# A change to a kernel

A Trainium2 kernel in raw Bass. Each change is traced through the code before it is run; then its result is given, and at the end why.

## The inputs

From the reference program:

~~~python
kernel_name = 'mk_decoder_preln_d4_seqx_r8_0f6668'
~~~

The reference program's inputs, by name, type and shape:

~~~text
x: float32 [64, 64, 128]
ctx_1024: float32 [64, 64, 128]
L0_attn_Wq: float32 [128, 128]
L0_attn_Wk: float32 [128, 128]
L0_attn_Wv: float32 [128, 128]
L0_attn_Wo: float32 [128, 128]
L0_attn_lq1: float32 [8]
L0_attn_lk1: float32 [8]
L0_attn_lq2: float32 [8]
L0_attn_lk2: float32 [8]
L0_attn_ln_g: float32 [16]
L0_attn_ln_b: float32 [16]
L0_ffn_q_node_w: float32 [15, 128]
L0_ffn_q_node_b: float32 [15]
L0_ffn_q_w1: float32 [16, 128, 64]
L0_ffn_q_b1: float32 [16, 64]
L0_ffn_q_w2: float32 [16, 64, 128]
L0_ffn_q_b2: float32 [16, 128]
L0_ffn_k_node_w: float32 [15, 128]
L0_ffn_k_node_b: float32 [15]
L0_ffn_k_w1: float32 [16, 128, 64]
L0_ffn_k_b1: float32 [16, 64]
L0_ffn_k_w2: float32 [16, 64, 128]
L0_ffn_k_b2: float32 [16, 128]
L0_ffn_v_node_w: float32 [15, 128]
L0_ffn_v_node_b: float32 [15]
L0_ffn_v_w1: float32 [16, 128, 64]
L0_ffn_v_b1: float32 [16, 64]
L0_ffn_v_w2: float32 [16, 64, 128]
L0_ffn_v_b2: float32 [16, 128]
L1_attn_Wqkv: float32 [128, 384]
L1_attn_bqkv: float32 [384]
L1_attn_Wout: float32 [128, 128]
L1_attn_bout: float32 [128]
L1_xattn_q_w: float32 [128, 128]
L1_xattn_k_w: float32 [128, 128]
L1_xattn_norm_w: float32 [128]
L1_xattn_gate_w: float32 [128, 128]
L1_xattn_gate_b: float32 [128]
L1_ffn_gate_w: float32 [128, 8]
L1_ffn_gate_b: float32 [8]
L1_ffn_sh_w1: float32 [128, 512]
L1_ffn_sh_b1: float32 [512]
L1_ffn_sh_w2: float32 [512, 128]
L1_ffn_sh_b2: float32 [128]
L1_ffn_ew1: float32 [8, 128, 512]
L1_ffn_eb1: float32 [8, 512]
L1_ffn_ew2: float32 [8, 512, 128]
L1_ffn_eb2: float32 [8, 128]
L2_attn_attention_mask: int32 [4, 512]
L2_attn_Wq: float32 [128, 128]
L2_attn_bq: float32 [128]
L2_attn_Wqa: float32 [128, 128]
L2_attn_bqa: float32 [128]
L2_attn_Wk: float32 [128, 128]
L2_attn_bk: float32 [128]
L2_attn_Wka: float32 [128, 128]
L2_attn_bka: float32 [128]
L2_attn_Wv: float32 [128, 128]
L2_attn_bv: float32 [128]
L2_attn_gamma: float32 [128]
L2_attn_beta: float32 [128]
L2_xattn_wq: float32 [128, 128]
L2_xattn_bq: float32 [128]
L2_xattn_wk: float32 [128, 128]
L2_xattn_bk: float32 [128]
L2_xattn_wv: float32 [128, 128]
L2_xattn_bv: float32 [128]
L2_xattn_wo: float32 [128, 128]
L2_xattn_bo: float32 [128]
L2_ffn_W1: float32 [512, 128]
L2_ffn_b1: float32 [512]
L2_ffn_W2: float32 [128, 512]
L2_ffn_b2: float32 [128]
L3_attn_Wq: float32 [128, 128]
L3_attn_bq: float32 [128]
L3_attn_Wk: float32 [128, 128]
L3_attn_bk: float32 [128]
L3_attn_Wv: float32 [128, 128]
L3_attn_bv: float32 [128]
L3_attn_Wo: float32 [128, 128]
L3_attn_bo: float32 [128]
L3_attn_gamma: float32 [128]
L3_attn_beta: float32 [128]
L3_attn_rel_bias: float32 [16, 32, 32]
L3_xattn_wq: float32 [4, 32, 32]
L3_xattn_wk: float32 [4, 32, 32]
L3_xattn_wv: float32 [4, 32, 32]
L3_xattn_bq: float32 [128]
L3_xattn_bk: float32 [128]
L3_xattn_bv: float32 [128]
L3_ffn_wr: float32 [8, 128]
L3_ffn_w1: float32 [8, 128, 512]
L3_ffn_b1: float32 [8, 512]
L3_ffn_w2: float32 [8, 512, 128]
L3_ffn_b2: float32 [8, 128]
~~~

## The kernel

This version passes the check below. Parts that the changes do not touch are left out, as marked.

~~~python
from contextlib import ExitStack
import concourse.bass as bass
from concourse import mybir
F32 = mybir.dt.float32
BF16 = mybir.dt.bfloat16
ALU = mybir.AluOpType
ACT = mybir.ActivationFunctionType
AX = mybir.AxisListType
P = 128
NB, SL = 64, 64
NT = NB * SL // P
GT = 4
NG = NT // GT
# ... lines 14 to 26 left out
class Signal:
    def __init__(self, sem, per):
        self.sem, self.per = sem, per
    def after(self, g, k=None):
        return g * self.per + (self.per if k is None else k)
class Chain:
    def __init__(self, sem, per):
        self.sem, self.per, self.k, self.base = sem, per, 0, 0
# ... lines 35 to 44 left out
        self.sem, self.k, self.dyn = sem, 0, 0
# ... lines 46 to 92 left out
class Norm:
    LINKS = 3
    def __init__(self, ph, tag="ln", width=1, out=None):
# ... lines 96 to 99 left out
        self.xn = out if out is not None else ph.sb(f"{tag}_xn", [P, GT, P])
# ... lines 101 to 174 left out
class Router:
    AHEAD = 2
    def __init__(self, nc, k, d, tag, shared):
# ... lines 178 to 190 left out
        self.cnt, self.before = ph.sb("cnt", [P, NBAT, E]), ph.sb("before", [P, NBAT + 1, BT, E], BF16)
# ... lines 192 to 214 left out
        self.slot_ready, self.scattered = c("slot_ready"), c("scattered", 16)
# ... lines 216 to 241 left out
    def scatter(self, pool, b, choices=(0, 1)):
# ... lines 243 to 248 left out
        for c in choices:
            u = 2 * b + c
            if u:
                pool.wait_ge(self.scattered.sem, self.scattered.after(self.BT * u - 1))
            for j in range(self.BT):
                at = self.slot[:, c, self.BT * b + j:self.BT * b + j + 1]
                pool.indirect_dma_start(out=k.slots[tag][:, :], out_offset=bass.IndirectOffsetOnAxis(ap=at, axis=0),
                                        in_=self.pay(b)[:, c, j, :], in_offset=None).then_inc(self.scattered.sem, 16)
    def link(self, v, ins, fill=None):
        ins.then_inc(self.links.sem, 1)
        self.links.k += 1
        if fill is not None:
# ... lines 261 to 382 left out
    def turn_x(self, pe, b, n, free):
        if free is not None:
# ... lines 385 to 415 left out
def attention(nc, k, d, tag, q, kk, vv, o=None, kv="self", width=8, qb=None, kb=None, vb=None,
# ... lines 417 to 438 left out
    attT = ph.sb("attT", [P, GT, P]) if o is not None else None
# ... lines 440 to 490 left out
    finishing = o is not None
    first_head = 0 if diff else 4
    block = nc.Block()
    with block:
# ... lines 495 to 517 left out
        def _(pool):
# ... lines 519 to 544 left out
            def bias_x(g):
                if ob is not None:
# ... lines 547 to 574 left out
        def _(v):
# ... lines 576 to 608 left out
            def take_v(n, other):
# ... lines 610 to 613 left out
                for seq in range(2):
# ... lines 615 to 621 left out
                    if vb is None:
# ... lines 623 to 643 left out
            def update(g):
# ... lines 645 to 649 left out
                if ob is not None:
# ... lines 651 to 785 left out
        def _(act):
# ... lines 787 to 806 left out
            def take_q(n):
                act.wait_ge(q_product.sem, q_product.after(n))
                if qb is None:
# ... lines 810 to 812 left out
            def take_k(n):
# ... lines 814 to 818 left out
                if kb is None:
# ... lines 820 to 1036 left out
def warping(nc, k, d, tag):
# ... lines 1038 to 1081 left out
    with nc.Block() as block:
        @block.sync
        def _(sp):
# ... lines 1085 to 1090 left out
            for n, (lo, hi) in enumerate(batches):
# ... lines 1092 to 1213 left out
        def _(act):
# ... lines 1215 to 1239 left out
            def stage_memory(g):
                if g >= 2:
                    act.wait_ge(k.projected[g % 2], 16 * len(jobs) * (g // 2))
                for n, (name, turned, bias) in enumerate(jobs):
                    act.wait_ge(projected.sem, projected.after(g, n + 1))
                    dst = stage[:, g % 2, n, :]
                    if bias is None:
# ... lines 1247 to 1250 left out
                for n, (name, turned, bias) in enumerate(jobs):
                    act.dma_start(k.memory[name][:, GN * g:GN * g + GN], stage[:, g % 2, n, :]).then_inc(k.projected[g % 2], 16)
            for g in range(NG):
                take_factors(g)
                square_sums(g)
                for n, (lo, hi) in enumerate(batches):
# ... lines 1257 to 1267 left out
        def _(pe):
# ... lines 1269 to 1307 left out
            def project_memory(g):
# ... lines 1309 to 1311 left out
                for n, (name, turned, bias) in enumerate(jobs):
# ... lines 1313 to 1330 left out
                    turn_memory(g + 1)
                project_memory(g)
            pe.wait_ge(followed.sem, SL)
            pe.wait_ge(staged.sem, staged.after(NG - 1))
            for a in range(2):
                for c in range(2):
                    last = pe.matmul(bounds[64 * c:64 * c + 64, a, :], C[:, a:a + SL], k.ident[0:NB, c:NB:2], start=True, stop=True)
            last.then_inc(limits.sem, 1)
            for g in range(NG):
                align(g)
    ph.close()
def trees(nc, k, d, tag):
    ph = Phase(nc, tag)
    NC, LV, LH = 8, 16, 64
    BT, NBAT = 8, NT // 8
    NTL = NT + LV - 1
    NQ = (NTL + 3) // 4
    RW_, RXS = 16, 5
    SCALE = float(P) ** -0.5
    WR = d["f0_leaf"].shape[1]
    nodes, nodeb = ph.sb("nodes", [P, 45]), ph.sb("nodeb", [P, 45])
    b1, b2 = ph.sb("b1", [P, NC]), ph.sb("b2", [32, P])
    leaf = ph.sb("leaf", [32, NC, P], mybir.dt.uint16)
    tri, ones = ph.sb("tri", [P, P], BF16), ph.sb("ones", [P, P], BF16)
    trif = ph.sb("trif", [P, P])
    lim, jt = ph.sb("lim", [P, NT]), ph.sb("jt", [P, NTL])
    stats, mv = ph.sb("stats", [P, NT, 6]), ph.sb("mv", [P, NT, 2])
    var, rstd, nmr = ph.sb("var", [P, NT]), ph.sb("rstd", [P, NT]), ph.sb("nmr", [P, NT])
    xn = ph.sb("xn", [P, NT, P])
    got_v = xn
    sc = ph.sb("sc", [P, BT * 3, 15])
    gy, gn = ph.sb("gy", [P, BT * 3, 15]), ph.sb("gn", [P, BT * 3, 15])
    s1, s2, s3 = ph.sb("s1", [P, BT * 3, 2]), ph.sb("s2", [P, BT * 3, 4]), ph.sb("s3", [P, BT, 3, 8])
    selq, selkv = ph.sb("selq", [P, NBAT, BT, 32]), ph.sb("selkv", [P, NT, 2, LV], BF16)
    cnt, before = ph.sb("cnt", [P, 2 * LV]), ph.sb("before", [P, NBAT + 1, BT, 2 * LV], BF16)
    places = ph.sb("places", [P, NT, 2, LV])
    total, tiles = ph.sb("total", [P, 2 * LV]), ph.sb("tiles", [P, 2, LV])
    ends, base, zz = ph.sb("ends", [P, 2, LV]), ph.sb("base", [P, 2, LV]), ph.sb("zz", [P, LV])
    more, past = ph.sb("more", [P, 2 * LV, NT], BF16), ph.sb("past", [P, 2, NTL, LV], BF16)
    who, table = ph.sb("who", [P, 2, NTL]), ph.sb("table", [P, 2, NTL], mybir.dt.int32)
    slotf, slot = ph.sb("slotf", [P, 2, NT]), ph.sb("slot", [P, 2, NT], mybir.dt.uint32)
    selneg = ph.sb("selneg", [32, NG, GN], BF16)
    h = ph.sb("h", [P, 2, GN])
    xs, xsT = ph.sb("xs", [P, RXS, 4, P]), ph.sb("xsT", [P, 2, GN])
    wt = ph.sb("wt", [P, RW_, WR])
    hs, ys = ph.sb("hs", [LH + 1, 2, GN]), ph.sb("ys", [P, 2, 4, P])
    got_k = ph.sb("got_k", [P, 2, GT, P])
    e, mx, rs = ph.sb("e", [P, GT, SL]), ph.sb("mx", [P, GT]), ph.sb("rs", [P, NG, GT])
    ebd = ph.sb("ebd", [P, 2, GT, P])
    qT = k.moe[:, 0:NB * SL].rearrange("p (g n) -> p g n", g=NG)
    kT = k.moe[:, NB * SL:2 * NB * SL].rearrange("p (g n) -> p g n", g=NG)
    selT, eT = kT[0:32, :, :], qT
    w1 = k.f0w[:, 0:1024].rearrange("p (c n) -> p c n", c=NC)
    w2 = k.f0w[:, 3072:4096].rearrange("p (c n) -> p c n", c=NC)
    H, Y, PJ, SC = ph.ps("H", [P, 2, 512]), ph.ps("Y", [P, 512]), ph.ps("PJ", [P, 512]), ph.ps("SC", [P, 512])
    XT, HS, YS = ph.ps("XT", [P, 512]), ph.ps("HS", [P, 512]), ph.ps("YS", [P, 512])
    slots, out_rows = k.leaf_slots, k.leaf_out
    def xT(g):
        lo = 1024 + 512 * g if g < 4 else 4096 + 512 * (g - 4)
        return k.f0w[:, lo:lo + 512]
    def turned(g):
        return (PJ[:, :], Y[:, :], H[:, 0, :], H[:, 1, :])[g % 4]
    def quad(j):
        return min(4, NTL - 4 * j)
    setup_in, ones_made, cleared, consts = ph.counter("setup_in"), ph.counter("ones_made"), ph.counter("cleared"), ph.counter("consts")
    var_ready, rstd_ready, nmr_ready, xn_ready = (ph.counter(n) for n in ("var_ready", "rstd_ready", "nmr_ready", "xn_ready"))
    x_turned, xT_ready, node_scores, scored = (ph.counter(n) for n in ("x_turned", "xT_ready", "node_scores", "scored"))
    sel_ready, sel_turned, selT_ready, selneg_ready = (ph.counter(n) for n in ("sel_ready", "sel_turned", "selT_ready", "selneg_ready"))
    before_ready, placed, places_taken, counted = (ph.counter(n) for n in ("before_ready", "placed", "places_taken", "counted"))
    table_ready, slot_ready, scattered = ph.counter("table_ready"), ph.counter("slot_ready"), [ph.counter(f"scattered{r}", 16) for r in range(2)]
    hidden, h_ready, tree_out, q_taken = ph.counter("hidden"), ph.counter("h_ready"), ph.counter("tree_out"), ph.counter("q_taken")
    wt_in = [ph.counter(f"wt_in{i}", 16) for i in range(RW_)]
    xs_in = [ph.counter(f"xs_in{i}", 16) for i in range(RXS)]
    xs_turned, xsT_ready, hs_out, hs_ready = (ph.counter(n) for n in ("xs_turned", "xsT_ready", "hs_out", "hs_ready"))
    ys_out, ys_ready = ph.counter("ys_out"), ph.counter("ys_ready")
    stored = [ph.counter(f"stored{i}", 16) for i in range(2)]
    k_in = [ph.counter(f"k_in{i}", 16 * GT) for i in range(2)]
    v_in = [ph.counter(f"v_in{g}", 16 * GT) for g in range(NG)]
    k_turned, kT_ready, scores, shifted, weights = (ph.counter(n) for n in ("k_turned", "kT_ready", "scores", "shifted", "weights"))
    w_turned, wT_ready, sums, values, x_updated = (ph.counter(n) for n in ("w_turned", "wT_ready", "sums", "values", "x_updated"))
# ... lines 1411 to 1424 stand in the diff
        @block.sync
        def _(sp):
            for dst, src in ((nodes[:, :], d["f0_nodes"]), (nodeb[:, :], d["f0_nodeb"]), (b1[:, :], d["f0_b1"][:, 0:NC]),
                             (b2[:, :], d["f0_b2"][0:32, 0:P]), (flat(leaf[:, :, :]), d["leaf"][0:32, 0:NC * P]),
                             (trif[:, :], d["tri_all"]), (lim[:, :], d["lim128"]), (jt[:, :], d["jt47"])):
                sp.dma_start(dst, src).then_inc(setup_in.sem, 16)
            def load_weights(n):
                r, i = n // NTL, n % NTL
                if n >= RW_:
                    sp.wait_ge(ys_out.sem, ys_out.after((n - RW_) // NTL * NQ + (n - RW_) % NTL // 4))
                at = sp.value_load(table[0:1, r, i:i + 1], min_val=0, max_val=(2 * LV - 1) * P)
                sp.dma_start(wt[:, n % RW_, :], d["f0_leaf"][bass.ds(at, P), :]).then_inc(wt_in[n % RW_].sem, 16)
            def load_slots(m):
                r, j = m // NQ, m % NQ
                if m >= RXS:
                    sp.wait_ge(xs_turned.sem, xs_turned.after(m - RXS))
                src = slots[r][4 * P * j:4 * P * j + P * quad(j), :].rearrange("(a p) c -> p a c", p=P)
                sp.dma_start(xs[:, m % RXS, 0:quad(j), :], src).then_inc(xs_in[m % RXS].sem, 16)
            def store_rows(m):
                r, j = m // NQ, m % NQ
                sp.wait_ge(ys_ready.sem, ys_ready.after(m))
                dst = out_rows[r][4 * P * j:4 * P * j + P * quad(j), :].rearrange("(a p) c -> p a c", p=P)
                sp.dma_start(dst, ys[:, m % 2, 0:quad(j), :]).then_inc(stored[m % 2].sem, 16)
            sp.wait_ge(table_ready.sem, 1)
            for m in range(4):
                for n in tiles_of(m):
                    load_weights(n)
            sp.wait_ge(scattered[0].sem, scattered[0].after(NT - 1))
            for m in range(RXS):
# ... lines 1454 to 1462 stand in the diff
                        load_weights(n)
        @block.gpsimd
        def _(pool):
            pool.memset(ones[:, :], 1.0)
            pool.memset(before[:, 0, :, :], 0.0).then_inc(ones_made.sem, 1)
            pool.memset(zz[:, :], 0.0)
            pool.memset(selq[:, :, :, :].rearrange("p u t n -> p (u t n)"), 0.0).then_inc(consts.sem, 1)
            pool.wait_ge(consts.sem, 1)
            pool.memset(hs[LH:LH + 1, :, :], 1.0).then_inc(consts.sem, 1)
            pool.wait_ge(consts.sem, 2)
            pool.memset(ebd[:, :, :, :].rearrange("p u t n -> p (u t n)"), 0.0).then_inc(cleared.sem, 1)
            def root(b):
                pool.wait_ge(var_ready.sem, var_ready.after(b))
                pool.tensor_tensor(rstd[:, slices(b)], var[:, slices(b)], k.neghalf[:, 0:BT], ALU.pow).then_inc(rstd_ready.sem, 1)
            for b in range(NBAT):
                root(b)
            pool.wait_ge(k.leaf_in, 64)
            for r in range(2):
                pool.wait_ge(slot_ready.sem, slot_ready.after(r))
                for t in range(NT):
                    if t and t % 8 == 0:
                        pool.wait_ge(scattered[r].sem, scattered[r].after(t - 1))
                    elif r and t == 0:
                        pool.wait_ge(scattered[0].sem, scattered[0].after(NT - 1))
                    pool.indirect_dma_start(out=slots[r][:, :], out_offset=bass.IndirectOffsetOnAxis(ap=slot[:, r, t:t + 1], axis=0),
                                            in_=xn[:, t, :], in_offset=None).then_inc(scattered[r].sem, 16)
            for g in range(NG):
                if g == 0:
                    pool.wait_ge(stored[0].sem, 16 * (NQ // 2))
                    pool.wait_ge(stored[1].sem, 16 * (NQ // 2))
                if g >= 2:
                    pool.wait_ge(k_turned.sem, k_turned.after(g - 2))
                for t in range(GT):
                    pool.indirect_dma_start(out=got_k[:, g % 2, t, :], out_offset=None, in_=out_rows[0][:, :],
                                            in_offset=bass.IndirectOffsetOnAxis(ap=slot[:, 0, GT * g + t:GT * g + t + 1], axis=0))\
                        .then_inc(k_in[g % 2].sem, 16)
            pool.wait_ge(stored[0].sem, 16 * NQ)
            pool.wait_ge(stored[1].sem, 16 * NQ)
            for u in range(2):
                pool.wait_ge(k_in[u].sem, k_in[u].after(NG // 2 - 1))
            for g in range(NG):
                if g and g % 2 == 0:
                    pool.wait_ge(v_in[g - 2].sem, 16 * GT)
                    pool.wait_ge(v_in[g - 1].sem, 16 * GT)
                for t in range(GT):
                    pool.indirect_dma_start(out=got_v[:, GT * g + t, :], out_offset=None, in_=out_rows[1][:, :],
                                            in_offset=bass.IndirectOffsetOnAxis(ap=slot[:, 1, GT * g + t:GT * g + t + 1], axis=0))\
                        .then_inc(v_in[g].sem, 16)
        @block.vector
        def _(v):
            def link(ins):
                links.link(v, ins)
            def norm(b):
                for t in range(BT * b, BT * b + BT):
                    last = v.bn_stats(stats[:, t, :], k.x[:, t, :])
                link(last)
                for t in range(BT * b, BT * b + BT):
                    last = v.bn_aggr(mv[:, t, :], stats[:, t, :])
                link(last)
                v.tensor_scalar(var[:, slices(b)], mv[:, slices(b), 1], LN_EPS, None, ALU.add).then_inc(var_ready.sem, 1)
            def shift_mean(b):
                v.wait_ge(rstd_ready.sem, rstd_ready.after(b))
                v.scalar_tensor_tensor(nmr[:, slices(b)], mv[:, slices(b), 0], -1.0, rstd[:, slices(b)], ALU.mult, ALU.mult).then_inc(nmr_ready.sem, 1)
            def decide(b):
                v.wait_ge(node_scores.sem, node_scores.after(b))
                v.tensor_tensor(sc[:, :, :].rearrange("p (t r) n -> p t (r n)", r=3), SC[:, 0:BT * 45].rearrange("p (t n) -> p t n", t=BT),
                                bc(nodeb[:, :], 1, [P, BT, 45]), ALU.add).then_inc(scored.sem, 1)
                v.wait_ge(scored.sem, scored.after(b))
                v.tensor_scalar(gy[:, :, :], sc[:, :, :], 0.0, None, ALU.is_ge)
                link(v.tensor_scalar(gn[:, :, :], sc[:, :, :], 0.0, None, ALU.is_lt))
            def split(n, src, dst):
                w = 2 << n
                v.tensor_tensor(dst[:, :, 0:2 * w:2], src[:, :, :], gn[:, :, w - 1:2 * w - 1], ALU.mult)
                return v.tensor_tensor(dst[:, :, 1:2 * w:2], src[:, :, :], gy[:, :, w - 1:2 * w - 1], ALU.mult)
            def levels(b):
                v.tensor_copy(s1[:, :, 0:1], gn[:, :, 0:1])
                link(v.tensor_copy(s1[:, :, 1:2], gy[:, :, 0:1]))
                link(split(0, s1, s2))
                link(split(1, s2, s3[:, :, :, :].rearrange("p t r n -> p (t r) n")))
                for a, g in enumerate((gn, gy)):
# ... lines 1543 to 1585 left out
            def take_rows(m):
                n = P * quad(m % NQ)
# ... lines 1588 to 1591 left out
            def take_results(m):
                n = quad(m % NQ)
# ... lines 1594 to 1622 left out
            v.tensor_copy(tri[:, :], trif[:, :]).then_inc(before_ready.sem, 1)
            v.wait_ge(consts.sem, 2)
            v.wait_ge(ones_made.sem, 1)
            for b in range(NBAT):
                decide(b)
                levels(b)
                count(b)
                if b:
                    take_places(b - 1)
            negate(0)
            negate(1)
            take_places(NBAT - 1)
            lay_tiles()
            v.wait_ge(places_taken.sem, NBAT)
            give_slots(0)
            make_table()
            give_slots(1)
            for g in range(2, NG):
                negate(g)
            v.wait_ge(cleared.sem, 1)
            for i in range(LAST + 2):
                if rows_at(i):
                    take_rows(i)
                if rows_at(i - 2):
                    take_results(i - 2)
                if i in scores_at:
                    shift(scores_at[i])
                if i in weights_at:
                    add_weights(weights_at[i])
                if i - 1 in values_at:
                    update(values_at[i - 1])
        @block.scalar
        def _(act):
            def normalize(b):
                act.wait_ge(nmr_ready.sem, nmr_ready.after(b))
                for t in range(BT * b, BT * b + BT):
                    last = act.activation(xn[:, t, :], k.x[:, t, :], ACT.Identity, bias=nmr[:, t:t + 1], scale=rstd[:, t:t + 1])
                last.then_inc(xn_ready.sem, 1)
            def take_x(g):
                act.wait_ge(x_turned.sem, x_turned.after(g))
                act.copy(xT(g), turned(g)).then_inc(xT_ready.sem, 1)
            def take_leaves(b):
                for n in range(2):
                    g = 2 * b + n
                    act.wait_ge(sel_turned.sem, sel_turned.after(g))
                    act.copy(selT[:, g, :], (XT, HS)[n][0:32, :]).then_inc(selT_ready.sem, 1)
            def relu(m):
                act.wait_ge(hidden.sem, hidden.after(m))
                act.activation(h[:, m % 2, :], H[:, m % 2, :], ACT.Relu, bias=b1[:, m % NC:m % NC + 1]).then_inc(h_ready.sem, 1)
            def take_q(g):
                act.wait_ge(tree_out.sem, tree_out.after(g))
                act.mul(qT[:, g, :], Y[:, :], SCALE).then_inc(q_taken.sem, 1)
            def relu_rows(m):
                act.wait_ge(hs_out.sem, hs_out.after(m))
                if m >= 2:
                    act.wait_ge(ys_out.sem, ys_out.after(m - 2))
                for a, n in enumerate(tiles_of(m)):
                    last = act.activation(hs[0:LH, m % 2, P * a:P * a + P], HS[0:LH, P * a:P * a + P], ACT.Relu, bias=wt[0:LH, n % RW_, 192:193])
                last.then_inc(hs_ready.sem, 1)
            def take_k(g):
                act.wait_ge(k_turned.sem, k_turned.after(g))
                act.copy(kT[:, g, :], PJ[:, :]).then_inc(kT_ready.sem, 1)
            def exps(g):
                act.wait_ge(shifted.sem, shifted.after(g))
                if g >= 2:
                    act.wait_ge(w_turned.sem, w_turned.after(g - 2))
                    act.wait_ge(sums.sem, sums.after(g - 2))
                for c in range(2):
                    rows = slice(64 * c, 64 * c + 64)
                    last = act.activation(ebd[rows, g % 2, :, rows], e[rows, :, :], ACT.Exp)
                last.then_inc(weights.sem, 1)
            def take_weights(g):
                act.wait_ge(w_turned.sem, w_turned.after(g))
                act.copy(eT[:, g, :], HS[:, :]).then_inc(wT_ready.sem, 1)
            act.wait_ge(setup_in.sem, 128)
            normalize(0)
            for b in range(NBAT):
                if b + 1 < NBAT:
                    normalize(b + 1)
                take_x(2 * b)
# ... lines 1703 to 1715 stand in the diff
                if rows_at(i - 1):
                    relu_rows(i - 1)
                if i in keys_at:
                    take_k(keys_at[i])
                if i - 1 in scores_at:
                    exps(scores_at[i - 1])
                if i in weights_at:
                    take_weights(weights_at[i])
        @block.tensor
        def _(pe):
            def turn_x(g):
                pe.wait_ge(xn_ready.sem, xn_ready.after(g // 2))
                if g >= 4:
                    pe.wait_ge(xT_ready.sem, xT_ready.after(g - 4))
                for t in range(GT):
                    last = pe.transpose(turned(g)[:, P * t:P * t + P], xn[:, GT * g + t, :], k.ident[:, :])
                last.then_inc(x_turned.sem, 1)
            def score_nodes(b):
                pe.wait_ge(xT_ready.sem, xT_ready.after(2 * b + 1))
                if b:
                    pe.wait_ge(scored.sem, scored.after(b - 1))
                for t in range(BT):
                    last = pe.matmul(SC[:, 45 * t:45 * t + 45], xT(2 * b + t // GT)[:, P * (t % GT):P * (t % GT) + P], nodes[:, :], start=True, stop=True)
                last.then_inc(node_scores.sem, 1)
            def turn_leaves(b):
                pe.wait_ge(sel_ready.sem, sel_ready.after(b))
                for n in range(2):
                    if b:
                        pe.wait_ge(selT_ready.sem, selT_ready.after(2 * b - 2 + n))
                    for t in range(GT):
                        last = pe.transpose((XT, HS)[n][0:32, P * t:P * t + P], selq[:, b, GT * n + t, :], k.ident[:, :])
                    last.then_inc(sel_turned.sem, 1)
            def place(b):
                pe.wait_ge(before_ready.sem, before_ready.after(b))
                pe.wait_ge(sel_ready.sem, sel_ready.after(b))
                if b:
                    pe.wait_ge(places_taken.sem, places_taken.after(b - 1))
                sb = selkv[:, slices(b), :, :].rearrange("p t r l -> p (t r l)")
                pe.matmul(YS[:, 0:W], tri[:, :], sb, start=True, stop=False)
                for j in range(1, BT):
                    pe.matmul(YS[:, 2 * LV * j:W], ones[:, :], sb[:, 0:W - 2 * LV * j], start=False, stop=False)
                pe.matmul(YS[:, 0:W], ones[:, :], before[:, b, :, :].rearrange("p t n -> p (t n)"), start=False, stop=True).then_inc(placed.sem, 1)
            def count_all():
                pe.wait_ge(before_ready.sem, before_ready.after(NBAT))
                pe.wait_ge(scored.sem, scored.after(NBAT - 1))
                pe.matmul(SC[:, 0:2 * LV], ones[:, :], before[:, NBAT, 0, :], start=True, stop=True).then_inc(counted.sem, 1)
            def make_hidden(m):
                g, c = m // NC, m % NC
                if c == 0:
                    pe.wait_ge(selneg_ready.sem, selneg_ready.after(g))
                if m >= 2:
                    pe.wait_ge(h_ready.sem, h_ready.after(m - 2))
                pe.matmul(H[:, m % 2, :], w1[:, c, :], xT(g), start=True, stop=False)
                pe.matmul(H[:, m % 2, :], leaf[:, c, :].bitcast(BF16), selneg[:, g, :], start=False, stop=True).then_inc(hidden.sem, 1)
            def add_leaf(m):
                g, c = m // NC, m % NC
                if c == 0:
                    if g:
                        pe.wait_ge(q_taken.sem, q_taken.after(g - 1))
                    pe.matmul(Y[:, :], b2[:, :], selT[:, g, :], start=True, stop=False)
                pe.wait_ge(h_ready.sem, h_ready.after(m))
                ins = pe.matmul(Y[:, :], w2[:, c, :], h[:, m % 2, :], start=False, stop=c == NC - 1)
                if c == NC - 1:
                    ins.then_inc(tree_out.sem, 1)
            def turn_rows(m):
                pe.wait_ge(xs_in[m % RXS].sem, xs_in[m % RXS].after(m // RXS))
                if m:
                    pe.wait_ge(xsT_ready.sem, xsT_ready.after(m - 1))
                else:
                    pe.wait_ge(selT_ready.sem, selT_ready.after(NG - 1))
                for a in range(quad(m % NQ)):
                    last = pe.transpose(XT[:, P * a:P * a + P], xs[:, m % RXS, a, :], k.ident[:, :])
                last.then_inc(xs_turned.sem, 1)
            def hide_rows(m):
                pe.wait_ge(xsT_ready.sem, xsT_ready.after(m))
                if m:
                    pe.wait_ge(hs_ready.sem, hs_ready.after(m - 1))
                for a, n in enumerate(tiles_of(m)):
                    pe.wait_ge(wt_in[n % RW_].sem, wt_in[n % RW_].after(n // RW_))
                    last = pe.matmul(HS[0:LH, P * a:P * a + P], wt[:, n % RW_, 0:LH], xsT[:, m % 2, P * a:P * a + P], start=True, stop=True)
                last.then_inc(hs_out.sem, 1)
            def yield_rows(m):
                pe.wait_ge(hs_ready.sem, hs_ready.after(m))
                if m:
                    pe.wait_ge(ys_ready.sem, ys_ready.after(m - 1))
                else:
                    pe.wait_ge(places_taken.sem, places_taken.after(NBAT - 1))
                for a, n in enumerate(tiles_of(m)):
                    last = pe.matmul(YS[:, P * a:P * a + P], hs[:, m % 2, P * a:P * a + P], wt[0:LH + 1, n % RW_, LH:LH + P], start=True, stop=True)
                last.then_inc(ys_out.sem, 1)
            def turn_k(g):
                pe.wait_ge(k_in[g % 2].sem, k_in[g % 2].after(g // 2))
                if g:
                    pe.wait_ge(kT_ready.sem, kT_ready.after(g - 1))
                for t in range(GT):
                    last = pe.transpose(PJ[:, P * t:P * t + P], got_k[:, g % 2, t, :], k.ident[:, :])
                last.then_inc(k_turned.sem, 1)
            def score(g):
                pe.wait_ge(kT_ready.sem, kT_ready.after(g))
                if g:
                    pe.wait_ge(shifted.sem, shifted.after(g - 1))
                pe.wait_ge(q_taken.sem, q_taken.after(g))
                for b in range(2 * GT):
                    c, t = b % 2, b // 2
                    tok = slice(SL * b, SL * b + SL)
                    last = pe.matmul(SC[64 * c:64 * c + 64, SL * t:SL * t + SL], qT[:, g, tok], kT[:, g, tok], start=True, stop=True)
                last.then_inc(scores.sem, 1)
            def turn_weights(g):
                pe.wait_ge(weights.sem, weights.after(g))
                if g:
                    pe.wait_ge(wT_ready.sem, wT_ready.after(g - 1))
                else:
                    pe.wait_ge(hs_ready.sem, hs_ready.after(2 * NQ - 1))
                for t in range(GT):
                    last = pe.transpose(HS[:, P * t:P * t + P], ebd[:, g % 2, t, :], k.ident[:, :])
                last.then_inc(w_turned.sem, 1)
            def weigh(g):
                pe.wait_ge(v_in[g].sem, 16 * GT)
                pe.wait_ge(wT_ready.sem, wT_ready.after(g))
                if g >= 2:
                    pe.wait_ge(x_updated.sem, x_updated.after(g - 2))
                elif g:
                    pe.wait_ge(ys_ready.sem, ys_ready.after(2 * NQ - 1))
                else:
                    pe.wait_ge(xsT_ready.sem, xsT_ready.after(2 * NQ - 1))
                where = (XT, YS)[g % 2]
                for t in range(GT):
                    last = pe.matmul(where[:, P * t:P * t + P], eT[:, g, P * t:P * t + P], got_v[:, GT * g + t, :], start=True, stop=True)
                last.then_inc(values.sem, 1)
            pe.wait_ge(setup_in.sem, 128)
            pe.wait_ge(k.f0_in, 32)
            turn_x(0)
            turn_x(1)
            for b in range(NBAT):
                if b + 1 < NBAT:
                    turn_x(2 * b + 2)
                    turn_x(2 * b + 3)
                score_nodes(b)
                if b:
                    place(b - 1)
                if b == 1:
                    turn_leaves(0)
# ... lines 1858 to 1870 stand in the diff
                if rows_at(i - 1):
                    hide_rows(i - 1)
                if rows_at(i - 2):
                    yield_rows(i - 2)
                if i in keys_at:
                    turn_k(keys_at[i])
                if i in scores_at:
                    score(scores_at[i])
                if i in weights_at:
                    turn_weights(weights_at[i])
                if i in values_at:
                    weigh(values_at[i])
    ph.close()
def memory_attention(nc, k, d, tag, r):
    ph = Phase(nc, tag)
    stats, mv = ph.sb("stats", [P, 2, GT, 6]), ph.sb("mv", [P, 2, GT, 2])
    var = ph.sb("var", [P, 2, 2, GT])
    root, nmr, up = ph.sb("root", [P, 2, 2, GT]), ph.sb("nmr", [P, 2, 2, GT]), ph.sb("up", [P, 2, GT])
    xn, raw = ph.sb("xn", [P, 4, GT, P]), ph.sb("raw", [P, GT, P])
    nv, cv = ph.sb("nv", [P, 4, GT, P + 1]), ph.sb("cv", [P, 4, GT, P + 1])
    mask = ph.sb("mask", [P, 2, SL])
    nT, xT = ph.sb("nT", [P, GN]), ph.sb("xT", [P, GN])
    qT, kl, km = ph.sb("qT", [P, GN]), ph.sb("kl", [P, GN]), ph.sb("km", [P, 2, GN])
    z, al = ph.sb("z", [P, GT, P]), ph.sb("al", [P, 3, GT, P])
    e, nmax, rs = ph.sb("e", [P, GT, P]), ph.sb("nmax", [P, GT]), ph.sb("rs", [P, GT])
    ebd = ph.sb("ebd", [P, 2, GT, 2, P])
    eT = ph.sb("eT", [P, GT, 2, P])
    hh = ph.sb("hh", [P, GT, P])
    PJ, TP, AV, S = ph.ps("PJ", [P, 2, 512]), ph.ps("TP", [P, 2, 512]), ph.ps("AV", [P, 2, 512]), ph.ps("S", [P, GT, 2, SL])
    RT = ph.ps("RT", [P, 512])
    r.banks(lambda n: TP[:, n, :], RT, RT)
    batch = {GT * b // 2 + 2: b for b in range(r.AHEAD)}
    setup_in, cleared = ph.counter("setup_in"), ph.counter("cleared")
    ctx_in = [ph.counter(f"ctx_in{r}", 16) for r in range(4)]
    var_ready, root_ready, nmr_ready = ph.counter("var_ready"), ph.counter("root_ready"), ph.counter("nmr_ready")
    raw_ready, xn_ready, n_ready, x_raised = ph.counter("raw_ready"), ph.counter("xn_ready"), ph.counter("n_ready"), ph.counter("x_raised")
    km_in = [ph.counter(f"km_in{r}", 16) for r in range(2)]
    turned, turned_taken = ph.counter("turned", 2), ph.counter("turned_taken", 2)
    products, products_taken, gate = ph.counter("products", 2), ph.counter("products_taken", 2), ph.counter("gate")
    z_ready, alpha = ph.counter("z_ready"), ph.counter("alpha")
    scores, shifted, weights = ph.counter("scores"), ph.counter("shifted"), ph.counter("weights")
    w_turned, wT_ready, values, values_taken = ph.counter("w_turned", 2), ph.counter("wT_ready", 2), ph.counter("values"), ph.counter("values_taken")
    x_updated = ph.counter("x_updated")
    links = ph.links("dve_links")
    within = lambda g: 0 <= g < NG
    steps = range(-2, NG + 1)
    grp = lambda ap: ap.rearrange("p (t n) -> p t n", t=GT)
    with nc.Block() as block:
        @block.sync
        def _(sp):
            sp.dma_start(flat(mask[:, :, :]), d["mask2"]).then_inc(setup_in.sem, 16)
            r.load(sp)
            WR = d["f1_sh"].shape[1]
            sp.dma_start(k.f0w[:, NB * SL:NB * SL + WR], d["f1_sh"]).then_inc(k.shared_in, 16)
            src = d["ctx"].rearrange("(t p) d -> p t d", p=P)
            for sem in k.projected:
                sp.wait_ge(sem, k.projections)
            sp.wait_ge(cleared.sem, 1)
            for g in range(NG):
                if g >= 2:
                    sp.wait_ge(scores.sem, scores.after(g - 2))
                sp.dma_start(km[:, g % 2, :], k.memory["x1_k"][:, GN * g:GN * g + GN]).then_inc(km_in[g % 2].sem, 16)
                if g >= 4:
                    sp.wait_ge(values.sem, values.after(g - 4))
                sp.dma_start(cv[:, g % 4, :, 0:P], src[:, GT * g:GT * g + GT, :]).then_inc(ctx_in[g % 4].sem, 16)
        @block.gpsimd
        def _(pool):
            pool.memset(nv[:, :, :, P], 1.0)
            pool.memset(cv[:, :, :, P], 1.0)
            pool.memset(ebd[:, :, :, :, :].rearrange("p z a b c -> p (z a b c)"), 0.0).then_inc(cleared.sem, 1)
            for g in range(NG):
                pool.wait_ge(var_ready.sem, var_ready.after(g))
                pool.tensor_tensor(root[:, g % 2, :, :].rearrange("p a t -> p (a t)"), var[:, g % 2, :, :].rearrange("p a t -> p (a t)"),
                                   k.neghalf[:, 0:2 * GT], ALU.pow).then_inc(root_ready.sem, 1)
                if g == 0:
                    r.prepare(pool)
                if g - 4 in (0, 2):
                    r.root(pool, (g - 4) // 2)
            r.scatter(pool, 0)
        @block.vector
# ... lines 1951 to 2033 left out
        def _(act):
# ... lines 2035 to 2058 left out
            def take_turned(g):
                for n, dst in enumerate((nT, xT)):
# ... lines 2061 to 2067 left out
            def take_products(g):
                for n, dst in enumerate((qT, kl)):
# ... lines 2070 to 2111 left out
        def _(pe):
# ... lines 2113 to 2124 left out
            def project(g):
                for n, (w, src) in enumerate((("x1_q", nT), ("x1_k", nT))):
# ... lines 2127 to 2193 left out
def pooling(nc, k, d, tag):
# ... lines 2195 to 2223 left out
    with nc.Block() as block:
# ... lines 2225 to 2235 left out
        def _(v):
# ... lines 2237 to 2283 left out
            for n, name in enumerate(("a2_bqa", "a2_bka")):
# ... lines 2285 to 2354 left out
        def _(pe):
# ... lines 2356 to 2389 left out
            def total(g, n, where, free):
                pe.wait_ge(summands[n].sem, summands[n].after(g))
                if g or n == 0:
                    if free is not None:
# ... lines 2394 to 2549 left out
def routed(nc, k, d, tag, shared, store=None):
# ... lines 2551 to 2576 left out
    cnt, before = ph.sb("cnt", [P, NBAT, E]), ph.sb("before", [P, NBAT + 1, BT, E])
# ... lines 2578 to 2610 left out
    slot_ready, scattered = ph.counter("slot_ready"), ph.counter("scattered", 16)
# ... lines 2612 to 2620 left out
    sent_by = [sum(n for j, (_, _, n) in enumerate(groups) if j % RY == r) for r in range(RY)]
# ... lines 2622 to 2625 left out
    def sent_after(i):
        return 16 * sum(n for j, (_, _, n) in enumerate(groups) if j % RY == i % RY and j <= i)
# ... lines 2628 to 2636 left out
    with nc.Block() as block:
        @block.sync
        def _(sp):
# ... lines 2640 to 2657 left out
            def load_slots(i):
                e, lo, n = groups[i]
                if shared:
                    at_x = sp.value_load(table[0:1, 0, i:i + 1], min_val=0, max_val=E * NB * SL)
                    src = slots[bass.ds(at_x, BLK), :]
                else:
                    src = slots[NB * SL * e + P * lo:NB * SL * e + P * (lo + n), :]
                if i >= RX:
                    sp.wait_ge(ys_ready.sem, ys_ready.after(i - RX))
                sp.dma_start(xs[:, i % RX, 0:n, :], src.rearrange("(j p) c -> p j c", p=P)).then_inc(xs_in[i % RX].sem, 16)
# ... lines 2668 to 2671 left out
            sp.wait_ge(scattered.sem, scattered.after(2 * NT - 1))
            for i in range(NGR):
                load_slots(i)
# ... lines 2675 to 2681 left out
            if store is not None:
# ... lines 2683 to 2688 left out
        def _(pool):
# ... lines 2690 to 2701 left out
            for b in range(NBAT):
                pool.wait_ge(slot_ready.sem, slot_ready.after(b))
                pool.wait_ge(copied.sem, copied.after(b))
                if b:
                    pool.wait_ge(scattered.sem, scattered.after(2 * BT * b - 1))
                for c in range(2):
                    for t in range(BT * b, BT * b + BT):
                        pool.indirect_dma_start(out=slots[:, :], out_offset=bass.IndirectOffsetOnAxis(ap=slot[:, c, t:t + 1], axis=0),
                                                in_=pay[:, c, t, :], in_offset=None).then_inc(scattered.sem, 16)
                if b + 3 < NBAT:
                    root(b + 3)
            for i, (e, lo, n) in enumerate(groups):
# ... lines 2714 to 2718 left out
        def _(v):
            def link(ins, fill=None):
                ins.then_inc(links.sem, 1)
                links.k += 1
                if fill is not None:
# ... lines 2724 to 2881 left out
        def _(act):
# ... lines 2883 to 2919 left out
            for i, (e, lo, n) in enumerate(groups):
# ... lines 2921 to 3037 left out
def mixture(nc, k, d, tag, shared, r, store=None):
# ... lines 3039 to 3078 left out
    slot_ready, scattered = r.slot_ready, r.scattered
# ... lines 3080 to 3088 left out
    sent_by = [sum(n for j, (_, _, n) in enumerate(groups) if j % RY == r) for r in range(RY)]
# ... lines 3090 to 3092 left out
    def sent_after(i):
        return 16 * sum(n for j, (_, _, n) in enumerate(groups) if j % RY == i % RY and j <= i)
# ... lines 3095 to 3106 left out
    with nc.Block() as block:
        @block.sync
        def _(sp):
# ... lines 3110 to 3120 left out
            def load_slots(i):
                e, lo, n = groups[i]
                if shared:
                    at_x = sp.value_load(table[0:1, 0, i:i + 1], min_val=0, max_val=E * NB * SL)
                    src = slots[bass.ds(at_x, BLK), :]
                else:
                    src = slots[NB * SL * e + P * lo:NB * SL * e + P * (lo + n), :]
                if i >= RX:
                    sp.wait_ge(ys_ready.sem, ys_ready.after(i - RX))
                sp.dma_start(xs[:, i % RX, 0:n, :], src.rearrange("(j p) c -> p j c", p=P)).then_inc(xs_in[i % RX].sem, 16)
# ... lines 3131 to 3134 left out
            sp.wait_ge(scattered.sem, scattered.after(2 * NT - 1))
            for i in range(NGR):
                load_slots(i)
# ... lines 3138 to 3144 left out
            if store is not None:
# ... lines 3146 to 3151 left out
        def _(pool):
# ... lines 3153 to 3159 left out
            for i, (e, lo, n) in enumerate(groups):
# ... lines 3161 to 3165 left out
        def _(v):
            def link(ins, fill=None):
                ins.then_inc(links.sem, 1)
                links.k += 1
                if fill is not None:
# ... lines 3171 to 3257 left out
        def _(act):
# ... lines 3259 to 3282 left out
            for i, (e, lo, n) in enumerate(groups):
# ... lines 3284 to 3572 left out
~~~

## The check

Each version is built for the chip and then run in the instruction-level simulator with its race detector on. The run must end, and the outputs must be finite and agree with the reference within bounds. A version can fail by a data race, a semaphore race, a deadlock, NaN or inf, wrong values, a read of memory that it has not written, or a refusal by the build. The simulator fills memory that was never written with NaN and refuses most reads of bytes that still belong to an earlier tile.

## Change 1, to the kernel above

~~~diff
--- before.py
+++ after.py
@@ -1411,14 +1411,21 @@
     links = ph.links("dve_links")
     W = BT * 2 * LV
     NM = NG * NC
-    ROWS_FROM = 26
-    LAST = 46
-    leaves_at = {8: 1, 14: 2, 20: 3}
-    keys_at = {max(16 + 2 * g, 8 * g - 15): g for g in range(NG)}
-    scores_at = {25 + 2 * g if g < NG - 1 else 42: g for g in range(NG)}
-    weights_at = {27 + 2 * g if g < NG - 1 else 44: g for g in range(NG)}
-    values_at = {31 + 2 * g: g for g in range(NG)}
+    ROWS_FROM = 22
+    LAST = 52
+    leaves_at = {6: 1, 11: 2, 16: 3}
+    keys_at = {i: g for g, i in enumerate((17, 19, 21, 23, 24, 26, 34, 42))}
+    scores_at = {i: g for g, i in enumerate((24, 26, 28, 30, 32, 34, 42, 49))}
+    weights_at = {i: g for g, i in enumerate((26, 28, 30, 32, 34, 36, 44, 51))}
+    values_at = {i: g for g, i in enumerate((32, 34, 36, 38, 40, 43, 46, 52))}
     rows_at = lambda m: 0 <= m < 2 * NQ
+    def chunk_at(i):
+        if i < NQ:
+            return ROWS_FROM + i
+        if i < 2 * NQ + 2:
+            return None if (i - NQ) % 2 else ROWS_FROM + NQ + (i - NQ) // 2
+        m = ROWS_FROM + NQ + (NQ + 2) // 2 + i - 2 * NQ - 2
+        return m if m < NM else None
     tiles_of = lambda m: range(NTL * (m // NQ) + 4 * (m % NQ), NTL * (m // NQ) + 4 * (m % NQ) + quad(m % NQ))
     slices = lambda b: slice(BT * b, BT * b + BT)
     with nc.Block() as block:
@@ -1454,9 +1461,11 @@
                 load_slots(m)
             for m in range(2 * NQ):
                 store_rows(m)
-                if m + RXS == NQ:
-                    sp.wait_ge(scattered[1].sem, scattered[1].after(NT - 1))
-                if rows_at(m + RXS):
+                if rows_at(m + RXS) and not NQ - RXS <= m < NQ - 1:
+                    if m == NQ - 1:
+                        sp.wait_ge(scattered[1].sem, scattered[1].after(NT - 1))
+                        for n in range(NQ, NQ + RXS - 1):
+                            load_slots(n)
                     load_slots(m + RXS)
                 if rows_at(m + 4):
                     for n in tiles_of(m + 4):
@@ -1703,13 +1712,13 @@
                 take_x(2 * b + 1)
             take_leaves(0)
             relu(0)
-            for m in range(LAST + ROWS_FROM + 1):
-                i = m - ROWS_FROM
-                if m + 1 < NM:
+            for i in range(-ROWS_FROM, LAST + 1):
+                m = chunk_at(i)
+                if m is not None and m + 1 < NM:
                     relu(m + 1)
                 if m in leaves_at:
                     take_leaves(leaves_at[m])
-                if m < NM and m % NC == NC - 1:
+                if m is not None and m % NC == NC - 1:
                     take_q(m // NC)
                 if i == 0:
                     act.wait_ge(cleared.sem, 1)
@@ -1858,13 +1867,13 @@
             place(NBAT - 1)
             count_all()
             make_hidden(0)
-            for m in range(LAST + ROWS_FROM + 1):
-                i = m - ROWS_FROM
-                if m + 1 < NM:
+            for i in range(-ROWS_FROM, LAST + 1):
+                m = chunk_at(i)
+                if m is not None and m + 1 < NM:
                     make_hidden(m + 1)
                 if m in leaves_at:
                     turn_leaves(leaves_at[m])
-                if m < NM:
+                if m is not None:
                     add_leaf(m)
                 if rows_at(i):
                     turn_rows(i)
~~~

### Trace

1. Hunks in order.
   - Constants: ROWS_FROM 26 to 22, LAST 46 to 52, and new tables `leaves_at`, `keys_at`, `scores_at`, `weights_at`, `values_at`. These move work touching XT, HS, YS, PJ, SC, Y, kT and eT. A new `chunk_at(i)` maps a loop step to a tree chunk m.
   - SP loop: the wait on `scattered[1]` and the loads of row blocks 12 to 16 move. Touches ring `xs` (5 slots), `xs_in`, DRAM `slots[1]`.
   - ACT loop: now runs over i, with m from `chunk_at`. Touches H, h, qT, selT.
   - PE loop: the same, for `make_hidden`, `turn_leaves`, `add_leaf`.

2. Sizes. NT = 64*64/128 = 32, LV = 16, so NTL = 47 and NQ = (47+3)//4 = 12. Row blocks run 0 to 23. NG = 8, NC = 8, NM = 64, RXS = 5.

3. Does `chunk_at` give every chunk exactly once?
   - i = -22 gives 0, and i = 11 gives 33.
   - For 12 <= i < 26, even steps give 34 (i=12), 35 (14), up to 40 (24); odd steps give None.
   - From i = 26, m = 22+12+7+i-26 = 41 at i = 26, and 63 at i = 48. i = 49 gives 64, which is not below NM, so None.
   All 64 are covered once. `m + 1 < NM` makes hidden chunks 1 to 63, with chunk 0 before the loop. PE and ACT use the same function, so their orders agree.

4. Do `None` values upset the other lookups? `m in leaves_at` with None is simply False, and the remaining uses are guarded by `m is not None`. No fault there.

5. Are leaves early enough? Batch 1 (g = 2, 3) is turned at m = 6, while `make_hidden(16)`, the first of g = 2, comes at m = 15. Batch 2 is turned at 11 and first used from 31; batch 3 at 16 and first used from 47. All precede i = 0 (m = 22), so XT and HS still serve only `turn_leaves`. `turn_rows(0)` waits on `selT_ready.after(NG - 1)`, which covers the last of them.

6. Does kT overwrite a selT still needed? `selT` is rows 0 to 31 of kT. The last PE read of selT[g] is `add_leaf(8g)`. For g = 5, chunk 40 runs at i = 24 and `turn_k(5)` at 26. For g = 6, chunk 48 is at i = 33 and the key at 34. For g = 7, chunk 56 is at 41 and the key at 42. `take_k` waits for `k_turned`, and the skill's TensorE page says matmuls start and complete in program order, so these reads precede the write. The vector-side `negate` reads are in lines left out.

7. SP loop by hand. Before it, `load_slots` covers blocks 0 to 4. Each trip starts with `store_rows(m)`, whose first line is `sp.wait_ge(ys_ready.sem, ys_ready.after(m))`. Then comes `if rows_at(m + RXS) and not NQ - RXS <= m < NQ - 1`.
   - m = 0 to 6: loads blocks 5 to 11.
   - m = 7, 8, 9, 10: the condition 7 <= m < 11 holds, so no block is loaded.
   - m = 11: waits for `scattered[1]`, loads 12, 13, 14, 15, then 16.
   - m = 12 to 18: loads 17 to 23.
   Every block is loaded once, so the coverage is right. The question left is when block 12 is loaded: only after `store_rows(11)` has passed its wait.

8. What must happen for `ys_ready.after(11)`? It is 12 with the one-step counter. `take_results(11)` on the vector queue supplies it, called as `if rows_at(i - 2): take_results(i - 2)`, that is at i = 13. Its body is left out, but the results it takes come from `yield_rows(11)`, which ends in `last.then_inc(ys_out.sem, 1)`. PE calls `yield_rows(i - 2)` at i = 13, and `hide_rows(11)` at i = 12.

9. What does PE do before that? At i = 12 the order is: `make_hidden(35)`, `add_leaf(34)`, then `if rows_at(i): turn_rows(i)`, and only afterwards `hide_rows(11)` and `yield_rows(10)`. `turn_rows(12)` begins with `pe.wait_ge(xs_in[m % RXS].sem, xs_in[m % RXS].after(m // RXS))`: index 2, trip 2, value 48 at 16 a DMA. Slot 2 receives blocks 2, 7 and 12. Blocks 2 and 7 give 32, and only block 12 gives 48.

10. Could another path release PE? Only SP's `load_slots` increments `xs_in` in the printed phase. SP at m = 10 needs `ys_ready` of 11, from `yield_rows(10)`, which itself stands after `turn_rows(12)` in PE's step 12. So SP in fact already stops at `store_rows(10)`, one trip earlier than step 7 suggested: blocks 0 to 9 have been yielded by i = 11, and block 10 has not. The cycle is: PE waits for block 12's load; that load waits on SP behind `store_rows(10)`; that waits on `take_results(10)`; that needs `yield_rows(10)`, behind PE's wait.

11. Does the queue order allow an escape? Waits on the PE sequence are passed in order; the TensorE page says only LDWEIGHTS is pulled ahead of matmuls, and nothing lets `yield_rows(10)` run past a wait that never clears. The previous lines loaded block 12 at m = 7, when `m + RXS == NQ`, after `yield_rows(7)` at i = 9, so no cycle existed. Here timing does not matter: every schedule reaches the same stop.

12. Does anything fail before this stop?
   - The weight ring: `load_weights` for tiles of m+4 waits on `ys_out` of older rows, at m <= 9 already satisfied in order.
   - xs slots: `load_slots(m)` waits for `xs_turned.after(m - RXS)`, so no slot is overwritten early.
   - H halves alternate under `h_ready.after(m - 2)`, and Y is protected by `q_taken`.
   - Keys start at i = 17, scores at 24, weights at 26, values at 32, all beyond i = 12, so none runs.
   - The gathers of pool wait on `stored` reaching 16*(NQ//2) = 96 each, which needs blocks 0 to 11 stored; block 10 never is, so pool stays there too.

13. Forecast. The moved load of block 12 stands behind stores whose data PE produces only after consuming block 12. Neither SP nor PE can advance, with ACT, vector and pool following. This is certain on every schedule and precedes all the rescheduled attention work, where no earlier race was found. A hang is expected.

Verdict before the run: it deadlocks (chance of passing: 3 in 100).

### Result

The version deadlocked.

~~~text
DeadlockException: Deadlock detected!
simulate(): machine quiescent with 5 timeline(s) still parked — deadlock:
  Core 0: PE waits for SP, SP waits for DVE, DVE waits for PE.
  Core 0: PE is stuck at I-7694 (EventSemaphore, just before kernel.py:1796): f0_xs_in2 (Sem155) is 32 and must be >= 48. SP I-5153 (DMACopy, kernel.py:1449) would add 16, but comes 23 instructions after I-5088, where SP is stuck; 2 more instructions would add to it.
  Core 0: SP is stuck at I-5088 (DMACopy, kernel.py:1454): f0_ys_ready (Sem163) is 10 and must be >= 11. DVE I-6468 (TensorCopy, kernel.py:1606) would add 1, but comes 3 instructions after I-6464, where DVE is stuck; 13 more instructions would add to it.
  Core 0: DVE is stuck at I-6464 (EventSemaphore, just before kernel.py:1600): f0_xs_turned (Sem158) is 12 and must be >= 13. PE I-7698 (Matmult, kernel.py:1796) would add 1, but comes 4 instructions after I-7694, where PE is stuck; 11 more instructions would add to it.
  Core 0: ACT is stuck at I-6877 (EventSemaphore, just before kernel.py:1689): f0_hs_out (Sem160) is 11 and must be >= 12. PE I-7706 (Matmult, kernel.py:1804) would add 1, but comes 8 instructions after I-7694, where PE is stuck; 12 more instructions would add to it.
  Core 0: PL is stuck at I-5946 (EventSemaphore, just before kernel.py:1505): f0_stored0 (Sem164) is 80 and must be >= 96. SP I-5088 (DMACopy, kernel.py:1454) would add 16, but SP is stuck at it; 6 more instructions would add to it.
~~~

## Trying a fix

Step 10 found this cycle: PE needs `f0_xs_in2` at 48 for block 12, and SP holds at `f0_ys_ready` 10 of 11, in `store_rows(10)`. The `NQ - 1` bounds set it off. Block 12 must be queued after `store_rows(9)`, the latest store that needs no later turn.

~~~diff
--- before.py
+++ after.py
@@ -1462,8 +1462,8 @@
             for m in range(2 * NQ):
                 store_rows(m)
-                if rows_at(m + RXS) and not NQ - RXS <= m < NQ - 1:
-                    if m == NQ - 1:
+                if rows_at(m + RXS) and not NQ - RXS <= m < NQ - 3:
+                    if m == NQ - 3:
                         sp.wait_ge(scattered[1].sem, scattered[1].after(NT - 1))
-                        for n in range(NQ, NQ + RXS - 1):
+                        for n in range(NQ, NQ + RXS - 3):
                             load_slots(n)
                     load_slots(m + RXS)
~~~

At m = 9 SP loads blocks 12, 13 and 14, then one block a trip up to 23 at m = 18. `yield_rows(9)` precedes `turn_rows(12)`, so the cycle opens. The wait on `scattered[1]` needs only pool's scatters, which precede pool's waits on `stored`. Slot reuse stays behind `xs_turned`. The remaining risk is the rescheduled attention tables, which never ran; their printed waits recount without a cycle, but vector bodies are left out. Chance of passing: 90 in 100.

The patched version passed the check.

The run confirms that the cycle is gone and that the rest of the rescheduled phase passes; the patched version was not run on a chip. The patch cures the fault. It gives up two trips of the deferral for blocks 12 to 14 and one for block 15. Blocks 14 and 15 are thereby loaded at m = 9 and m = 10, as before the change. The try's "must be queued after `store_rows(9)`" is too strict: that is the latest place that works, and loading from m = 8 would serve too.

## Why change 1 failed

The rule comes from the code: each engine passes its waits in program order, so a load that PE waits for must not stand behind a store whose rows PE yields only after that wait. Before the change, block 12 was loaded at m = 7, behind no store later than `store_rows(7)`, whose rows PE yields at i = 9. A chip would be harmed likewise; the Trainium skill's page on debugging hangs names unsatisfiable semaphore waits as a cause of a kernel hang.

The trace in hindsight. Steps 9 and 10 decided it and hold; step 7 is right that block 12 stands behind `store_rows(11)`, and step 10 found that SP stops already at `store_rows(10)`. Step 12 foresaw where pool would stay. Step 1 is false where it says "loads of row blocks 12 to 16 move": block 16 was loaded at m = 11 before and still is, so 12 to 15 move. Step 10 also left out that DVE is held already by `take_rows(12)`, one call before `take_results(10)`. Step 8 rested on left-out bodies of the vector calls; the message's ys_ready entry, a DVE TensorCopy, bears it out. The failing run did not reach what steps 6 and 12 say of the work from i = 17 on, nor the use of batch 3 from chunk 47 in step 5. The patched version ran that work and passed.

To carry over. When a load into a ring is deferred behind a store loop, check which store's wait it now stands behind. Then check that no engine on which that store's data depends waits, earlier in its own program order, for the deferred load, directly or through another engine.
